# A change to a kernel

A Trainium2 kernel in raw Bass. Each change is traced through the code before it is run; then its result is given, and at the end why.

## The inputs

From the reference program:

~~~python
kernel_name = 'mk_prb_d1_jaxref_r4_7d77a6'
~~~

The reference program's inputs, by name, type and shape:

~~~text
L0_attn_queries: float32 [4, 1024, 256]
L0_attn_Wq: float32 [256, 1024]
L0_attn_Wkv: float32 [256, 2048]
L0_attn_Wout: float32 [1024, 256]
L0_attn_bout: float32 [256]
L0_ffn_w_gate: float32 [704, 256]
L0_ffn_w_up: float32 [704, 256]
L0_ffn_w_down: float32 [256, 704]
~~~

## The kernel

This version passes the check below. Parts that the changes do not touch are left out, as marked.

~~~python
from contextlib import ExitStack
import numpy as np
import concourse.bass as bass
from concourse import mybir
F32 = mybir.dt.float32
F32R = mybir.dt.float32r
I32 = mybir.dt.int32
ALU = mybir.AluOpType
ACT = mybir.ActivationFunctionType
AX = mybir.AxisListType
P = 128
BATCH, SEQ, D = 4, 1024, 256
HEADS, DH, ROT = 16, 64, 32
INNER = HEADS * DH
FF = 704
BLOCK16 = 16
TOK = BATCH * SEQ
TILES = TOK // P
DC = D // P
FT = -(-FF // P)
FPAD = FT * P
FH = FF // 2
PAIRS = INNER // P
STEPS = BATCH * PAIRS
QT = SEQ // P
WP = 3 * P
GRP = 4
GCOL = GRP * P
SCALE = DH ** -0.5
EPS = 1e-5
EXPONENT = 0x7F800000
ROUND_AT = 1.5 * 2.0 ** 22
TIE_DOWN = 1.0 + 2.0 ** -21
HI, LO = 0, 1
PARTS = ((HI, HI), (LO, HI), (HI, LO))
class Chain:
    def __init__(self, eng, sem):
        self.eng, self.sem, self.base, self.n = eng, sem, 0, 0
    def turn(self, base):
        self.base, self.n = base, 0
    def mark(self, ins):
        ins.then_inc(self.sem, 1)
        self.n += 1
    def wait(self):
        self.eng.wait_ge(self.sem, self.base + self.n)
    def link(self, ins, beside=None):
        self.mark(ins)
        if beside:
            beside()
        self.wait()
def blocks(ap):
    return ap.rearrange("p (n c) -> p n c", c=BLOCK16)
def spread(ap):
    return ap.unsqueeze(2).to_broadcast([P, ap.shape[1], BLOCK16])
def scale_steps(v, src, tmp):
    nb = src.shape[1] // BLOCK16
    amax, scale, inv = (a[:, 0:nb] for a in tmp[0:3])
# ... lines 58 to 63 left out
def block_scales(nc, chain, src, tmp, beside=()):
    for k, step in enumerate(scale_steps(nc.vector, src, tmp)):
        chain.link(step(), beside[k] if k < len(beside) else None)
def round_steps(v, m_v, src, dst, tmp):
    cols = src.shape[1]
    scale, inv = (a[:, 0:cols // BLOCK16] for a in tmp[1:3])
    y, m = (a[:, 0:cols] for a in tmp[3:5])
    return [
        lambda: v.tensor_tensor(blocks(y), blocks(src), spread(inv), ALU.mult),
        lambda: m_v.tensor_scalar(m.bitcast(I32), y.bitcast(I32), EXPONENT, None, ALU.bitwise_and),
        lambda: m_v.tensor_scalar(m, m, 1.0, ROUND_AT, ALU.max, ALU.mult),
        lambda: v.tensor_tensor(y, y, m, ALU.add),
        lambda: v.tensor_tensor(y, y, m, ALU.subtract),
        lambda: v.tensor_tensor(blocks(dst), blocks(y), spread(scale), ALU.mult),
    ]
def round_blocks(nc, chain, src, dst, tmp, beside=()):
    *steps, last = round_steps(nc.vector, nc.vector, src, dst, tmp)
    for k, step in enumerate(steps):
        chain.link(step(), beside[k] if k < len(beside) else None)
    return last()
SCALE_OPS = 4
X_OPS = SCALE_OPS + 2
H_OPS = SCALE_OPS + 3
def weights_part(nc, sb, psum, sem, io, kept):
# ... lines 88 to 94 left out
    scale = sb("scale", [P, FT * D // BLOCK16], F32)
# ... lines 96 to 103 left out
    tables_in, w_ff_in, x_in, wp_loaded = sem("tables_in"), [sem(f"w_ff_in{i}") for i in range(3)], sem("x_in"), [sem(f"wp_loaded{i}") for i in range(2)]
    pads, chain_s, quantised = sem("pads"), sem("w_chain"), sem("w_quantised")
# ... lines 106 to 109 left out
    wgT, wdT, x_all, mean, rstd = kept["wgT"], kept["wdT"], kept["x_all"], kept["mean"], kept["rstd"]
# ... lines 111 to 119 left out
    with nc.Block() as block:
        @block.sync
        def _(sp):
            full = FF // P
            for w, name in enumerate(("w_gate", "w_up")):
                rows = w_in[:, w, :].rearrange("p (t k) -> p t k", k=D)
                sp.dma_start(rows[:, 0:full, :],
                             io[name][0:full * P, :].rearrange("(t p) k -> p t k", p=P)).then_inc(w_ff_in[w], 16)
                sp.dma_start(rows[0:FF - full * P, full, :], io[name][full * P:FF, :]).then_inc(w_ff_in[w], 16)
            sp.dma_start(wd_in[:, :].rearrange("p (o k) -> p o k", o=DC)[:, :, 0:FF],
                         io["w_down"].rearrange("(o p) k -> p o k", p=P)).then_inc(w_ff_in[2], 16)
            sp.dma_start(ident[:, :], io["tables"][:, 0:P]).then_inc(tables_in, 16)
            sp.dma_start(x_all[:, :].rearrange("p (t d) -> p t d", d=D),
                         io["x"].rearrange("(t p) d -> p t d", p=P)).then_inc(x_in, 16)
            sp.dma_start(kept["bout"][:, :].rearrange("p (t d) -> p t d", d=D)[:, 0, :],
                         io["bout"].partition_broadcast(P)).then_inc(tables_in, 16)
            sp.dma_start(wo_in[:, :].rearrange("p (c n) -> p c n", c=PAIRS),
                         io["Wout"].rearrange("(c p) n -> p c n", p=P)).then_inc(wo_loaded, 16)
            for pr in range(PAIRS):
                u = pr % 2
                if pr >= 2:
                    sp.wait_ge(wp_low, pr - 1)
                sp.dma_start(wp_in[:, u, :], io["w_pairs"][pr]).then_inc(wp_loaded[u], 16)
                if pr >= 1:
                    sp.wait_ge(wp_low, pr)
                    sp.dma_start(io["wp_scratch"][pr - 1], wp_hl[:, 1 - u, :, :].bitcast(F32)).then_inc(wp_stored[1 - u], 16)
            sp.wait_ge(wp_low, PAIRS)
            sp.dma_start(io["wp_scratch"][PAIRS - 1], wp_hl[:, 1, :, :].bitcast(F32)).then_inc(wp_stored[1], 16)
            for u in range(2):
                sp.wait_ge(wp_stored[u], 16 * PAIRS // 2)
            sp.wait_ge(tables_in, 32)
        @block.gpsimd
        def _(pool):
            used, full = FF % P, FF // P
            nc.gpsimd.memset(w_in[used:P, :, full * D:FT * D], 0.0).then_inc(pads, 1)
            pool.wait_ge(pads, 1)
            nc.gpsimd.memset(wd_in[:, :].rearrange("p (o k) -> p o k", o=DC)[:, :, FF:FPAD], 0.0).then_inc(pads, 1)
            for pr in range(PAIRS):
                u = pr % 2
                pool.wait_ge(wp_high, pr + 1)
                nc.gpsimd.tensor_tensor(wp_hl[:, u, LO, :], wp_in[:, u, :], wp_hl[:, u, HI, :].bitcast(F32),
                                        ALU.subtract).then_inc(wp_low, 1)
            pool.wait_ge(wo_high, 1)
            nc.gpsimd.tensor_tensor(wo[:, LO, :], wo_in[:, :], wo[:, HI, :].bitcast(F32), ALU.subtract)
        @block.vector
        def _(dve):
            chain = Chain(dve, chain_s)
            def low_parts(n):
                dve.wait_ge(high_out, n + 1)
                for src, dst in outputs(n, *units[n]):
                    last = nc.vector.tensor_tensor(dst[LO], src, dst[HI].bitcast(F32), ALU.subtract)
                last.then_inc(low_out, 1)
            def statistics(k):
                if k == 0:
                    dve.wait_ge(x_in, 16)
                for t in range(GRP * k, GRP * (k + 1)):
                    nc.vector.bn_stats(stats[:, t, :], x_all[:, t * D:(t + 1) * D]).then_inc(stats_done, 1)
            dve.wait_ge(pads, 2)
            beside = [lambda k=k: statistics(k) for k in range(TILES // GRP)]
            for w in range(2):
                dve.wait_ge(w_ff_in[w], 32)
                block_scales(nc, chain, w_in[:, w, :], tmp)
                round_blocks(nc, chain, w_in[:, w, :], wq8[:, w, :], tmp).then_inc(quantised, 1)
                if w == 1:
                    low_parts(0)
                    low_parts(1)
            dve.wait_ge(w_ff_in[2], 16)
            block_scales(nc, chain, wd_in[:, :], tmp, beside[0:4])
            low_parts(2)
            low_parts(3)
            round_blocks(nc, chain, wd_in[:, :], wd8[:, :], tmp, beside[4:8]).then_inc(quantised, 1)
            dve.wait_ge(tables_in, 32)
            for t in range(1, GRP):
                nc.vector.tensor_copy(kept["bout"][:, t * D:(t + 1) * D], kept["bout"][:, 0:D])
            dve.wait_ge(stats_done, TILES)
            v = nc.vector
            even, odd = stats[:, :, 1], stats[:, :, 4]
            total, diff, spread, var, root = (a[:, :] for a in ln)
            chain.link(v.tensor_tensor(total, even, odd, ALU.add))
            chain.link(v.tensor_scalar(mean[:, :], total, 0.5, None, ALU.mult))
            chain.link(v.tensor_tensor(diff, even, odd, ALU.subtract))
            chain.link(v.tensor_tensor(spread, stats[:, :, 2], stats[:, :, 5], ALU.add))
            chain.link(v.scalar_tensor_tensor(out=diff, in0=diff, scalar=0.25, in1=diff, op0=ALU.mult, op1=ALU.mult))
            chain.link(v.scalar_tensor_tensor(out=var, in0=spread, scalar=1.0 / D, in1=diff, op0=ALU.mult, op1=ALU.add))
            v.tensor_scalar(var, var, EPS, None, ALU.add).then_inc(var_ready, 1)
            dve.wait_ge(sd_ready, 1)
            chain.link(v.reciprocal(root, root))
            chain.link(v.tensor_tensor(total, root, root, ALU.mult))
            chain.link(v.scalar_tensor_tensor(out=total, in0=total, scalar=-0.5, in1=var, op0=ALU.mult, op1=ALU.mult))
            chain.link(v.scalar_tensor_tensor(out=rstd[:, :], in0=total, scalar=1.5, in1=root, op0=ALU.add, op1=ALU.mult))
            for n in range(4, len(units)):
                low_parts(n)
        @block.scalar
        def _(act):
            def high_parts(n):
                act.wait_ge(turned, n + 1)
                for src, dst in outputs(n, *units[n]):
                    last = nc.scalar.activation(dst[HI], src, ACT.Copy)
                last.then_inc(high_out, 1)
            def high_pair(pr):
                u = pr % 2
                act.wait_ge(wp_loaded[u], 16 * (pr // 2 + 1))
                if pr >= 2:
                    act.wait_ge(wp_stored[u], 16 * (pr // 2))
                nc.scalar.activation(wp_hl[:, u, HI, :], wp_in[:, u, :], ACT.Copy).then_inc(wp_high, 1)
            for pairs, tiles in (((0, 1), (0, 1)), ((2, 3), (2, 3)), ((4, 5, 6, 7), ())):
                for pr in pairs:
                    high_pair(pr)
                for n in tiles:
                    high_parts(n)
            act.wait_ge(wo_loaded, 16)
            nc.scalar.activation(wo[:, HI, :], wo_in[:, :], ACT.Copy).then_inc(wo_high, 1)
            for n in range(4, len(units)):
                high_parts(n)
            act.wait_ge(var_ready, 1)
            nc.scalar.activation(ln[4][:, :], ln[3][:, :], ACT.Sqrt).then_inc(sd_ready, 1)
        @block.tensor
        def _(pe):
            pe.wait_ge(tables_in, 32)
            for n, (kind, w, c) in enumerate(units):
                pe.wait_ge(quantised, w + 1 if kind == "gu" else 3)
                if n >= 2:
                    pe.wait_ge(low_out, n - 1)
                dst = ps[n % 2]
                if kind == "gu":
                    for t in range(FT):
                        last = nc.tensor.transpose(dst[:, t * P:(t + 1) * P],
                                                   wq8[:, w, t * D + c * P:t * D + (c + 1) * P], ident[:, :])
                else:
                    for j in range(c, min(c + 4, FT)):
                        for o in range(DC):
                            at = (j - c) * D + o * P
                            last = nc.tensor.transpose(dst[:, at:at + P],
                                                       wd8[:, o * FPAD + j * P:o * FPAD + (j + 1) * P], ident[:, :])
                last.then_inc(turned, 1)
def ffn_part(nc, sb, psum, sem, io, kept):
    NG = TILES // GRP
    xn = sb("xn", [P, 2, GRP * D], F32)
# ... lines 258 to 263 left out
    xnT = sb("xnT", [P, GRP, 2, DC, P], F32R)
    xqT = sb("xqT", [P, GRP, 2, DC, P], F32R)
    sg = sb("sg", [P, FF], F32)
    h = sb("h", [P, FF], F32)
    hq = sb("hq", [P, FPAD], F32)
    hT = sb("hT", [P, 2, FT, P], F32R)
    xb = sb("xb", [P, 2, GRP * D], F32)
    res = sb("res", [P, 2, D], F32)
    turn = psum("turn", [P, 2 * 512], F32)
    x_ps = psum("x_ps", [P, 512], F32)
    gate_ps = psum("gate_ps", [P, 2, 512], F32)
    up_ps = psum("up_ps", [P, 2, 512], F32)
    down_ps = psum("down_ps", [P, 512], F32)
    chain_s, pool_chain = sem("f_chain"), sem("f_pool_chain")
    h_summed, h_rounded = sem("h_summed"), sem("h_rounded")
    pad_zero, first_ready = sem("pad_zero"), sem("first_ready")
    x_normed, x_steps, y_ready, group_ready = sem("x_normed"), sem("x_steps"), sem("y_ready"), sem("group_ready")
    x_turned, x_high, x_low = sem("x_turned"), sem("x_high"), sem("x_low")
    xn_stored = sem("xn_stored")
    bias_added = sem("bias_added")
    gate_up, silu_done, h_done, hq_ready = sem("gate_up"), sem("silu_done"), sem("h_done"), sem("hq_ready")
    h_turned, h_high, h_low, down_done = sem("h_turned"), sem("h_high"), sem("h_low"), sem("down_done")
    res_ready, res_stored = sem("res_ready"), [sem(f"res_stored{i}") for i in range(2)]
    x_all, mean, rstd, ident = kept["x_all"], kept["mean"], kept["rstd"], kept["ident"]
    wgT, wdT = kept["wgT"], kept["wdT"]
    def groups(eng, group):
        group(0, 0)
        group(1, 1)
        with eng.Fori(1, NG // 2 - 1) as n:
            group(n * 2, 0)
            group(n * 2 + 1, 1)
        group(NG - 2, 0)
        group(NG - 1, 1)
    def ahead(g, k):
        return type(g) is not int or g + k < NG
    def h_tmp(t):
        return tmp[0], scales[:, t % 2, :], *tmp[2:]
    def x_parts(t):
        for to, c0 in ((xnT, 0), (xqT, 2 * P)):
            yield to[:, t], x_ps[:, c0:c0 + 2 * P].rearrange("p (c n) -> p c n", c=DC)
    with nc.Block() as block:
        @block.vector
        def _(dve):
            chain = Chain(dve, chain_s)
            def x_step(g, u, k):
                if k == 0:
                    dve.wait_ge(x_normed, g)
                else:
                    dve.wait_ge(x_steps, X_OPS * (g - 1) + k)
                if k == SCALE_OPS:
                    dve.wait_ge(y_ready, g)
                steps = (scale_steps(nc.vector, xn[:, u, :], xtmp)
                         + round_steps(nc.gpsimd, nc.vector, xn[:, u, :], xq[:, u, :], xtmp)[1:3])
                steps[k]().then_inc(x_steps, 1)
            def normalise(g, u, t):
                if t == 0:
                    if not (type(g) is int and g < 2):
                        dve.wait_ge(x_turned, GRP * (g - 1))
                        dve.wait_ge(group_ready, g - 1)
                at = g * GRP + t
                ins = nc.vector.tensor_scalar(
                    xn[:, u, t * D:(t + 1) * D], x_all[:, bass.ds(at * D, D)], mean[:, bass.ds(at, 1)],
                    rstd[:, bass.ds(at, 1)], ALU.subtract, ALU.mult)
                if t == GRP - 1 and not (type(g) is int and g == 0):
                    ins.then_inc(x_normed, 1)
                return ins
            def low_x(n, t, i):
                if i == 0:
                    dve.wait_ge(x_high, n + 1)
                to, src = list(x_parts(t))[i]
                ins = nc.vector.tensor_tensor(to[:, LO], src, to[:, HI].bitcast(F32), ALU.subtract)
                if i == 1:
                    ins.then_inc(x_low, 1)
            def low_h(n):
                dve.wait_ge(h_high, n + 1)
                nc.vector.tensor_tensor(hT[:, LO, :, :], turn[:, 0:FPAD].rearrange("p (c n) -> p c n", c=FT),
                                        hT[:, HI, :, :].bitcast(F32), ALU.subtract).then_inc(h_low, 1)
            def add_rest(g, u, t):
                dve.wait_ge(down_done, g * GRP + t + 1)
                dve.wait_ge(bias_added, g + 1)
                if not (type(g) is int and g * GRP + t < 2):
                    dve.wait_ge(res_stored[t % 2], 16 * (g * 2 + t // 2))
                nc.vector.tensor_tensor(res[:, t % 2, :], down_ps[:, 0:D], xb[:, u, t * D:(t + 1) * D],
                                        ALU.add).then_inc(res_ready, 1)
            def group(g, u):
                chain.turn(first_ops + g * GRP * H_OPS)
                for t in range(GRP):
                    n = g * GRP + t
                    early = type(n) is int and n < 2
                    later = []
                    if t == 0 and ahead(g, 2):
                        for tile in range(GRP):
                            normalise(g + 2, u, tile)
                        later = [lambda k=k: x_step(g + 2, u, k) for k in range(SCALE_OPS)]
                    if t == 2 and ahead(g, 2):
                        later = [lambda k=k: x_step(g + 2, u, k) for k in range(SCALE_OPS, X_OPS)]
                    dve.wait_ge(silu_done, n + 1)
                    nc.vector.tensor_tensor(h[:, :].rearrange("p (a n) -> p a n", a=2),
                                            sg[:, :].rearrange("p (a n) -> p a n", a=2),
                                            up_ps[:, :, 0:FH], ALU.mult).then_inc(h_done, 1)
                    dve.wait_ge(h_done, n + 1)
                    block_scales(nc, chain, h[:, :], h_tmp(t), later)
                    if not early:
                        low_h(n - 2)
                    if not (type(n) is int and n == 0):
                        dve.wait_ge(hq_ready, n)
                    scaled, masked, bounded, summed, _, _ = round_steps(nc.vector, nc.vector, h[:, :], hq[:, 0:FF], h_tmp(t))
                    for step in (scaled, masked, bounded):
                        chain.link(step())
                    summed().then_inc(h_summed, 1)
                    if ahead(g, 1):
                        for i in range(2):
                            low_x(n + GRP, t, i)
                    if t >= 2:
                        add_rest(g, u, t - 2)
                    elif not early:
                        add_rest(g - 1, 1 - u, GRP + t - 2)
            nc.vector.memset(hq[:, FF:FPAD], 0.0).then_inc(pad_zero, 1)
            for t in range(GRP):
                chain.mark(normalise(0, 0, t))
            chain.wait()
            block_scales(nc, chain, xn[:, 0, :], tmp)
            round_blocks(nc, chain, xn[:, 0, :], xq[:, 0, :], tmp).then_inc(first_ready, 1)
            first_ops = chain.n
            for t in range(GRP):
# ... lines 389 to 391 left out
            for t in range(GRP):
                for i in range(2):
                    low_x(t, t, i)
            groups(dve, group)
            for t in (GRP - 2, GRP - 1):
                low_h(TILES - GRP + t)
                add_rest(NG - 1, 1, t)
        @block.gpsimd
        def _(pool):
            chain = Chain(pool, pool_chain)
            def x_steps_of(g, u):
                scaled, _, _, added, rounded, last = round_steps(nc.gpsimd, nc.vector, xn[:, u, :], xq[:, u, :], xtmp)
                def scale():
                    pool.wait_ge(x_steps, X_OPS * (g - 1) + SCALE_OPS)
                    scaled().then_inc(y_ready, 1)
                def add_and_subtract():
                    chain.turn((g - 1) * 2)
                    pool.wait_ge(x_steps, X_OPS * g)
                    chain.link(added())
                    chain.link(rounded())
                return scale, add_and_subtract, lambda: last().then_inc(group_ready, 1)
            def round_h(n, t):
                *_, rounded, last = round_steps(nc.gpsimd, nc.vector, h[:, :], hq[:, 0:FF], h_tmp(t))
                pool.wait_ge(h_summed, n + 1)
                rounded().then_inc(h_rounded, 1)
                if not (type(n) is int and n == 0):
                    pool.wait_ge(h_turned, n)
                pool.wait_ge(h_rounded, n + 1)
                last().then_inc(hq_ready, 1)
            def bias(g, u):
                nc.gpsimd.tensor_tensor(xb[:, u, :], x_all[:, bass.ds(g * GRP * D, GRP * D)], kept["bout"][:, :],
                                        ALU.add).then_inc(bias_added, 1)
            def group(g, u):
                x_work = x_steps_of(g + 2, u) if ahead(g, 2) else (None,) * 3
                for t in range(GRP):
                    if t == GRP - 1 and ahead(g, 1) and not (type(g) is int and g == 0):
                        pool.wait_ge(res_ready, g * GRP)
                    if t and x_work[t - 1]:
                        x_work[t - 1]()
                    if t == GRP - 1 and ahead(g, 1):
                        bias(g + 1, 1 - u)
                    round_h(g * GRP + t, t)
            for work in x_steps_of(1, 1):
                work()
            bias(0, 0)
            groups(pool, group)
        @block.scalar
        def _(act):
            def high_x(n, t):
                act.wait_ge(x_turned, n + 1)
                if t == 0 and not (type(n) is int and n == 0):
                    act.wait_ge(xn_stored, 4 * n)
                for to, src in x_parts(t):
                    ins = nc.scalar.activation(to[:, HI], src, ACT.Copy)
                ins.then_inc(x_high, 1)
            def high_h(n):
                act.wait_ge(h_turned, n + 1)
                if not (type(n) is int and n == 0):
                    act.wait_ge(down_done, n)
                nc.scalar.activation(hT[:, HI, :, :], turn[:, 0:FPAD].rearrange("p (c n) -> p c n", c=FT),
                                     ACT.Copy).then_inc(h_high, 1)
            def silu(n):
                act.wait_ge(gate_up, n + 1)
                if not (type(n) is int and n == 0):
                    act.wait_ge(h_done, n)
                nc.scalar.activation(sg[:, :].rearrange("p (a n) -> p a n", a=2), gate_ps[:, :, 0:FH],
                                     ACT.Silu).then_inc(silu_done, 1)
            def group(g, u):
                for t in range(GRP):
                    n = g * GRP + t
                    if t + 1 < GRP or ahead(g, 1):
                        silu(n + 1)
                    if ahead(g, 1):
                        high_x(n + GRP, t)
                    if not (type(n) is int and n == 0):
                        high_h(n - 1)
            for t in range(GRP):
                high_x(t, t)
            silu(0)
            groups(act, group)
            high_h(TILES - 1)
        @block.tensor
        def _(pe):
            def turn_x(n, u, t):
                if not (type(n) is int and n == 0):
                    pe.wait_ge(x_low, n)
                for i, src in enumerate((xn, xq)):
                    for c in range(DC):
                        ins = nc.tensor.transpose(x_ps[:, (DC * i + c) * P:(DC * i + c + 1) * P],
                                                  src[:, u, t * D + c * P:t * D + (c + 1) * P], ident[:, :])
                ins.then_inc(x_turned, 1)
            def gate_and_up(n, t):
                pe.wait_ge(x_low, n + 1)
                for w, ps in enumerate((gate_ps, up_ps)):
                    if not (type(n) is int and n == 0):
                        pe.wait_ge(h_done if w else silu_done, n)
                    for a in range(2):
                        k = 0
# ... lines 490 to 501 left out
            def down(n):
                pe.wait_ge(h_low, n + 1)
                if not (type(n) is int and n == 0):
                    pe.wait_ge(res_ready, n)
                k = 0
                for hs, ws in PARTS:
                    for j in range(FT):
                        ins = nc.tensor.matmul(down_ps[:, 0:D], hT[:, hs, j, :], wdT[:, ws, j * D:(j + 1) * D],
                                               start=k == 0, stop=k == 3 * FT - 1)
                        k += 1
                ins.then_inc(down_done, 1)
            def group(g, u):
                for t in range(GRP):
                    n = g * GRP + t
                    if t + 1 < GRP or ahead(g, 1):
                        gate_and_up(n + 1, (t + 1) % GRP)
                    if ahead(g, 1):
                        if t == 0:
                            pe.wait_ge(group_ready, g + 1)
                        turn_x(n + GRP, 1 - u, t)
                    if not (type(n) is int and n < 2):
                        down(n - 2)
                    if not (type(n) is int and n == 0):
                        turn_h(n - 1)
# ... lines 526 to 535 left out
        def _(sp):
            def store_x(g):
                sp.wait_ge(x_low, (g + 1) * GRP)
                sp.dma_start(io["xn_scratch"][bass.ds(g * GRP, GRP)].rearrange("t p n -> p t n"),
                             xnT[:, :, :, :, :].rearrange("p t h c n -> p t (h c n)").bitcast(F32)).then_inc(xn_stored, 16)
            def group(g, more):
                for t in range(GRP):
                    n = g * GRP + t
                    if more and t == GRP - 2:
                        store_x(g + 1)
                    sp.wait_ge(res_ready, n + 1)
                    sp.dma_start(io["part_scratch"][bass.ds(n, 1)].rearrange("t p n -> p (t n)"),
                                 res[:, t % 2, :]).then_inc(res_stored[t % 2], 16)
            store_x(0)
            with sp.Fori(0, NG - 1) as g:
                group(g, True)
            group(NG - 1, False)
            sp.wait_ge(xn_stored, 16 * NG)
            for u in range(2):
                sp.wait_ge(res_stored[u], 16 * TILES // 2)
def misc_table():
    table = {}
    def job(name, s, k):
        table[name, s, k] = len(table)
# ... lines 560 to 574 left out
ROUNDS = 8
K0, K1, Q0, Q1 = 0, 1, 2, 3
CHUNK_ROUND = {1: K0, 2: K1, 3: Q0, 5: Q1}
SLOTS = 8
UNITS = 2 * QT
HALVES = 2 * STEPS
def attention_part(nc, sb, psum, sem, io, kept):
# ... lines 582 to 615 left out
    tables_in, cleared = sem("a_tables_in"), sem("cleared")
# ... lines 617 to 629 left out
    def scoring(s):
        return 0 <= s < STEPS
    def adds_before(half):
        return half * (QT - 1)
    with nc.Block() as block:
# ... lines 635 to 701 left out
            def turn_max(s, half):
                begin("turn", s, half)
                pe.wait_ge(max_done, 2 * s + half + 1)
                nc.tensor.transpose(misc_ps[:, 0:P], max_cols[half][:, :], ident[:, :]).then_inc(misc_done, 1)
# ... lines 706 to 770 left out
            def combine(s, half):
                dve.wait_ge(half_maxed, s * UNITS + (half + 1) * QT)
                cols = max_cols[half][:, :].rearrange("p (h n) -> p h n", h=2)[:, :, 0:GRP]
                nc.vector.tensor_reduce(cols, half_max[:, half, :, :, :], axis=AX.X, op=ALU.min).then_inc(max_done, 1)
# ... lines 775 to 804 left out
            def normalise(half):
                b = half % 2
                dve.wait_ge(inv_spread[b], 32 * (half // 2 + 1))
                dve.wait_ge(o_copied, half + 1)
                if half >= 2:
                    dve.wait_ge(o_stored[b], 16 * (half // 2))
                nc.vector.tensor_tensor(o_norm[b][:, :], o_raw[b][:, :], inv_rows[b][:, :], ALU.mult).then_inc(normed, 1)
# ... lines 812 to 842 left out
        def _(pool):
            def add_rotated(s, chunk):
                n = 4 * s + chunk
                a = n % 2
                pool.wait_ge(shuffle_done, n + 1)
                if n >= 2:
                    pool.wait_ge(lo_done, n - 1)
                nc.gpsimd.tensor_tensor(turned[a][:, :], straight[a][:, :], shuffled[a][:, :], ALU.add).then_inc(turn_done, 1)
            def add_tile(n):
                half, kt = divmod(n, QT)
                if kt == 0:
                    return
                b = half % 2
                pool.wait_ge(exp_done, n + 1)
                if kt == 1:
                    if half >= 2:
                        pool.wait_ge(misc_done, job["sum", half // 2 - 1, b] + 1)
                    first = prob[(n - 1) % SLOTS][:, :, :]
                else:
                    pool.wait_ge(added, adds_before(half) + kt - 1)
                    first = acc[b][:, :, :]
                nc.gpsimd.tensor_tensor(acc[b][:, :, :], first, prob[n % SLOTS][:, :, :], ALU.add).then_inc(added, 1)
            for s in range(-2, STEPS + 1):
                for r in range(ROUNDS):
                    if scoring(s):
                        add_tile(s * UNITS + 2 * r)
                    if r - 1 in CHUNK_ROUND and scoring(s + 2):
                        add_rotated(s + 2, CHUNK_ROUND[r - 1])
                    if scoring(s):
                        add_tile(s * UNITS + 2 * r + 1)
        @block.scalar
        def _(act):
# ... lines 875 to 897 left out
            def copy_o(half):
                act.wait_ge(pv_done, (half + 1) * QT)
                if half >= 2:
                    act.wait_ge(normed, half - 1)
                nc.scalar.activation(o_raw[half % 2][:, :], o_ps[:, :], ACT.Copy).then_inc(o_copied, 1)
            def copy_sums(half):
                act.wait_ge(misc_done, job["sum", half // 2, half % 2] + 1)
                if half >= 2:
                    act.wait_ge(sum_stored, 16 * (half - 1))
                nc.scalar.activation(sum_rows[half % 2][:, :], misc_ps[:, :], ACT.Copy).then_inc(sums_copied, 1)
            for s in range(-2, STEPS + 1):
                for r in range(ROUNDS):
# ... lines 910 to 927 left out
        def _(sp):
            def load_wqk(s):
# ... lines 930 to 932 left out
                sp.dma_start(wqk[s % 2][:, :, :, :].rearrange("p h c n -> p (h c) n").bitcast(F32),
                             io["wp_scratch"][s % PAIRS].rearrange("p h (c n) -> p (h c) n", c=DC)[:, :, 0:2 * P]).then_inc(wqk_loaded[s % 2], 16)
            def load_wv(group):
                if group >= 2:
                    sp.wait_ge(misc_done, job["v", 2 * group - 3, 1] + 1)
                for j in range(2):
                    sp.dma_start(wv[group % 2][:, :, :, j, :].rearrange("p h c n -> p (h c) n").bitcast(F32),
                                 io["wp_scratch"][(2 * group + j) % PAIRS].rearrange("p h (c n) -> p (h c) n", c=DC)[:, :, 2 * P:3 * P]).then_inc(wv_loaded[group % 2], 16)
            def load_x(b, half):
                if b:
# ... lines 943 to 945 left out
                sp.dma_start(xT[:, 4 * half:4 * half + 4, :, :, :].rearrange("p t h c n -> p t (h c n)").bitcast(F32),
                             io["xn_scratch"][at:at + 4].rearrange("t p n -> p t n")).then_inc(x_loaded[half], 16)
            def store_sums(half):
                b = half % 2
# ... lines 950 to 953 left out
            def spread_inverse(half):
# ... lines 955 to 958 left out
                for head in range(2):
                    sp.dma_start(inv_rows[b][head * DH:(head + 1) * DH, :],
                                 io["inv_scratch"][b, head].partition_broadcast(DH)).then_inc(inv_spread[b], 16)
            def store_o(half):
                s, b = divmod(half, 2)
# ... lines 964 to 966 left out
            load_x(0, 0)
            sp.dma_start(rope[:, :, :].rearrange("p c n -> p (c n)"), io["tables"][:, P:P + 2 * SEQ]).then_inc(tables_in, 16)
            load_x(0, 1)
            sp.dma_start(own[:, :], io["tables"][:, P + 2 * SEQ:]).then_inc(tables_in, 16)
            load_wv(0)
            load_wqk(1)
# ... lines 973 to 994 left out
                sp.wait_ge(o_stored[b], 16 * STEPS)
def output_part(nc, sb, psum, sem, io, kept):
    wo = kept["wo"]
    o_in = [sb(f"o_in{i}", [P, PAIRS, GCOL], F32) for i in range(2)]
    o_hl = [sb(f"o_hl{i}", [P, 2, PAIRS, GCOL], F32R) for i in range(2)]
    rest = [sb(f"rest{i}", [P, GRP, D], F32) for i in range(2)]
    out = [sb(f"out{i}", [P, GRP, D], F32) for i in range(2)]
    ps = [psum(f"out_ps{i}", [P, 512], F32) for i in range(4)]
    o_loaded = [sem(f"o_loaded{i}") for i in range(2)]
    rest_loaded = [sem(f"rest_loaded{i}") for i in range(2)]
    o_high, o_low, mult_done, out_ready = sem("oh"), sem("ol"), sem("mult_done"), sem("out_ready")
    stored = [sem(f"stored{i}") for i in range(2)]
    def turns(eng, step):
        for u in range(2):
            step(0, u, True)
        with eng.Fori(1, BATCH) as b:
            for u in range(2):
                step(b, u, False)
    with nc.Block() as block:
        @block.sync
        def _(sp):
            def load(b, u, first):
                if not first:
                    sp.wait_ge(o_low, GRP * (b * 2 + u - 1))
                sp.dma_start(o_in[u][:, :, :], io["o_scratch"][bass.ds(b * PAIRS, PAIRS), :, u * GCOL:(u + 1) * GCOL]
                             .rearrange("s p n -> p s n")).then_inc(o_loaded[u], 16)
                if not first:
                    sp.wait_ge(out_ready, GRP * (b * 2 + u - 1))
                sp.dma_start(rest[u][:, :, :], io["part_scratch"][bass.ds((b * 2 + u) * GRP, GRP)]
                             .rearrange("t p n -> p t n")).then_inc(rest_loaded[u], 16)
            def store(b, u):
                sp.wait_ge(out_ready, GRP * (b * 2 + u + 1))
                sp.dma_start(io["out"][bass.ds((b * 2 + u) * GRP, GRP)].rearrange("t p n -> p t n"),
                             out[u][:, :, :]).then_inc(stored[u], 16)
            load(0, 0, True)
            load(0, 1, True)
            with sp.Fori(0, BATCH - 1) as b:
                for u in range(2):
                    load(b + 1, u, False)
                    store(b, u)
            store(BATCH - 1, 0)
            store(BATCH - 1, 1)
            for u in range(2):
                sp.wait_ge(stored[u], 16 * BATCH)
        @block.scalar
        def _(act):
            def step(b, u, first):
                act.wait_ge(o_loaded[u], 16 * (b + 1))
                if not first:
                    act.wait_ge(mult_done, GRP * (b * 2 + u - 1))
                for t in range(GRP):
                    nc.scalar.activation(o_hl[u][:, HI, :, t * P:(t + 1) * P], o_in[u][:, :, t * P:(t + 1) * P],
                                         ACT.Copy).then_inc(o_high, 1)
            turns(act, step)
        @block.vector
        def _(dve):
            def split(n, u):
                for t in range(GRP):
                    cols = slice(t * P, (t + 1) * P)
                    dve.wait_ge(o_high, n * GRP + t + 1)
                    nc.vector.tensor_tensor(o_hl[u][:, LO, :, cols], o_in[u][:, :, cols],
                                            o_hl[u][:, HI, :, cols].bitcast(F32), ALU.subtract).then_inc(o_low, 1)
            def sums(b, u, first):
                dve.wait_ge(rest_loaded[u], 16 * (b + 1))
                if not first:
                    dve.wait_ge(stored[u], 16 * b)
                for t in range(GRP):
                    dve.wait_ge(mult_done, (b * 2 + u) * GRP + t + 1)
                    nc.vector.tensor_tensor(out[u][:, t, :], ps[t][:, 0:D], rest[u][:, t, :], ALU.add).then_inc(out_ready, 1)
            split(0, 0)
            split(1, 1)
            sums(0, 0, True)
            split(2, 0)
            sums(0, 1, True)
            split(3, 1)
            sums(1, 0, False)
            with dve.Fori(2, BATCH) as b:
                split(b * 2, 0)
                sums(b - 1, 1, False)
                split(b * 2 + 1, 1)
                sums(b, 0, False)
            sums(BATCH - 1, 1, False)
        @block.tensor
        def _(pe):
            def step(b, u, first):
                for t in range(GRP):
                    pe.wait_ge(o_low, (b * 2 + u) * GRP + t + 1)
                    if not (first and u == 0):
                        pe.wait_ge(out_ready, (b * 2 + u - 1) * GRP + t + 1)
                    k = 0
                    for os, ws in PARTS:
                        for c in range(PAIRS):
                            ins = nc.tensor.matmul(ps[t][:, 0:D], o_hl[u][:, os, c, t * P:(t + 1) * P],
                                                   wo[:, ws, c * D:(c + 1) * D], start=k == 0, stop=k == 3 * PAIRS - 1)
                            k += 1
                    ins.then_inc(mult_done, 1)
            turns(pe, step)
def build(nc, io):
    with ExitStack() as whole:
        def keep(name, shape, dt):
            return whole.enter_context(nc.sbuf_tensor(name, shape, dt))
        def sem(name):
            return whole.enter_context(nc.semaphore(name))
        kept = {
            "ident": keep("ident", [P, P], F32),
            "wo": keep("wo", [P, 2, PAIRS * D], F32R),
        }
        def part(body):
            with ExitStack() as ctx:
                body(nc,
                     lambda name, shape, dt: ctx.enter_context(nc.sbuf_tensor(name, shape, dt)),
                     lambda name, shape, dt: ctx.enter_context(nc.psum_tensor(name, shape, dt)),
                     sem, io, kept)
        with ExitStack() as early:
            def hold(name, shape, dt):
                kept[name] = early.enter_context(nc.sbuf_tensor(name, shape, dt))
            hold("bout", [P, GRP * D], F32)
            hold("x_all", [P, TILES * D], F32)
            hold("mean", [P, TILES], F32)
            hold("rstd", [P, TILES], F32)
            hold("wgT", [P, 2, DC, 2, FF], F32R)
            hold("wdT", [P, 2, FT * D], F32R)
            part(weights_part)
            part(ffn_part)
        part(attention_part)
        part(output_part)
def shape_constants():
# ... lines 1122 to 1132 left out
def kernel(L0_attn_queries, L0_attn_Wq, L0_attn_Wkv, L0_attn_Wout, L0_attn_bout, L0_ffn_w_gate, L0_ffn_w_up, L0_ffn_w_down):
    import concourse.bacc as bacc
    from concourse.bass_utils import run_bass_kernel_spmd
    def by_pair(w):
        return np.asarray(w).reshape(DC, P, PAIRS, P).transpose(2, 1, 0, 3)
# ... lines 1138 to 1151 left out
    io = {k[len("in_"):]: nc.dram_tensor(k, a.shape, F32, kind="ExternalInput").ap() for k, a in arrays.items()}
    io["out"] = nc.dram_tensor("out", (TILES, P, D), F32, kind="ExternalOutput").ap()
    io["wp_scratch"] = nc.dram_tensor("wp_scratch", (PAIRS, P, 2, DC * WP), F32).ap()
    io["xn_scratch"] = nc.dram_tensor("xn_scratch", (TILES, P, 2 * DC * P), F32).ap()
    io["part_scratch"] = nc.dram_tensor("part_scratch", (TILES, P, D), F32).ap()
    io["o_scratch"] = nc.dram_tensor("o_scratch", (STEPS, P, SEQ), F32).ap()
    io["sum_scratch"] = nc.dram_tensor("sum_scratch", (2, 2, GCOL), F32).ap()
    io["inv_scratch"] = nc.dram_tensor("inv_scratch", (2, 2, GCOL), F32).ap()
# ... lines 1160 to 1163 left out
~~~

## The check

Each version is built for the chip and then run in the instruction-level simulator with its race detector on. The run must end, and the outputs must be finite and agree with the reference within bounds. A version can fail by a data race, a semaphore race, a deadlock, NaN or inf, wrong values, a read of memory that it has not written, or a refusal by the build. The simulator fills memory that was never written with NaN and refuses most reads of bytes that still belong to an earlier tile. The race detector takes semaphore waits and drains, with what follows from them, as order. Queue order serves between TensorE's matmuls and transposes, except in the row-tile case below; on another engine it does not order a compute instruction's write after an earlier compute instruction's read, whatever the distance. It also counts as data races, when nothing orders them, two engines on one PSUM bank and 32-partition quadrant, reads included; two matmuls from different row tiles of one tiling mode into one bank and quadrant; and two Pool instructions in which different Q7 cores both read or both write the same 16 partitions, the cores being counted from each operand's start partition. A wait on an engine's compute instruction covers its earlier compute instructions. Most reads of SBUF or PSUM bytes last written under another tensor's name are refused, padding included.

## Change 1, to the kernel above

~~~diff
--- before.py
+++ after.py
@@ -131,8 +131,6 @@
             sp.dma_start(ident[:, :], io["tables"][:, 0:P]).then_inc(tables_in, 16)
             sp.dma_start(x_all[:, :].rearrange("p (t d) -> p t d", d=D),
                          io["x"].rearrange("(t p) d -> p t d", p=P)).then_inc(x_in, 16)
-            sp.dma_start(kept["bout"][:, :].rearrange("p (t d) -> p t d", d=D)[:, 0, :],
-                         io["bout"].partition_broadcast(P)).then_inc(tables_in, 16)
             sp.dma_start(wo_in[:, :].rearrange("p (c n) -> p c n", c=PAIRS),
                          io["Wout"].rearrange("(c p) n -> p c n", p=P)).then_inc(wo_loaded, 16)
             for pr in range(PAIRS):
@@ -147,7 +145,7 @@
             sp.dma_start(io["wp_scratch"][PAIRS - 1], wp_hl[:, 1, :, :].bitcast(F32)).then_inc(wp_stored[1], 16)
             for u in range(2):
                 sp.wait_ge(wp_stored[u], 16 * PAIRS // 2)
-            sp.wait_ge(tables_in, 32)
+            sp.wait_ge(tables_in, 16)
         @block.gpsimd
         def _(pool):
             used, full = FF % P, FF // P
@@ -188,9 +186,7 @@
             low_parts(2)
             low_parts(3)
             round_blocks(nc, chain, wd_in[:, :], wd8[:, :], tmp, beside[4:8]).then_inc(quantised, 1)
-            dve.wait_ge(tables_in, 32)
-            for t in range(1, GRP):
-                nc.vector.tensor_copy(kept["bout"][:, t * D:(t + 1) * D], kept["bout"][:, 0:D])
+            dve.wait_ge(tables_in, 16)
             dve.wait_ge(stats_done, TILES)
             v = nc.vector
             even, odd = stats[:, :, 1], stats[:, :, 4]
@@ -207,6 +203,8 @@
             chain.link(v.tensor_tensor(total, root, root, ALU.mult))
             chain.link(v.scalar_tensor_tensor(out=total, in0=total, scalar=-0.5, in1=var, op0=ALU.mult, op1=ALU.mult))
             chain.link(v.scalar_tensor_tensor(out=rstd[:, :], in0=total, scalar=1.5, in1=root, op0=ALU.add, op1=ALU.mult))
+            dve.wait_ge(chain_s, chain.n)
+            v.scalar_tensor_tensor(out=kept["shift"][:, :], in0=mean[:, :], scalar=-1.0, in1=rstd[:, :], op0=ALU.mult, op1=ALU.mult)
             for n in range(4, len(units)):
                 low_parts(n)
         @block.scalar
@@ -235,7 +233,7 @@
             nc.scalar.activation(ln[4][:, :], ln[3][:, :], ACT.Sqrt).then_inc(sd_ready, 1)
         @block.tensor
         def _(pe):
-            pe.wait_ge(tables_in, 32)
+            pe.wait_ge(tables_in, 16)
             for n, (kind, w, c) in enumerate(units):
                 pe.wait_ge(quantised, w + 1 if kind == "gu" else 3)
                 if n >= 2:
@@ -267,7 +265,6 @@
     h = sb("h", [P, FF], F32)
     hq = sb("hq", [P, FPAD], F32)
     hT = sb("hT", [P, 2, FT, P], F32R)
-    xb = sb("xb", [P, 2, GRP * D], F32)
     res = sb("res", [P, 2, D], F32)
     turn = psum("turn", [P, 2 * 512], F32)
     x_ps = psum("x_ps", [P, 512], F32)
@@ -280,20 +277,14 @@
     x_normed, x_steps, y_ready, group_ready = sem("x_normed"), sem("x_steps"), sem("y_ready"), sem("group_ready")
     x_turned, x_high, x_low = sem("x_turned"), sem("x_high"), sem("x_low")
     xn_stored = sem("xn_stored")
-    bias_added = sem("bias_added")
     gate_up, silu_done, h_done, hq_ready = sem("gate_up"), sem("silu_done"), sem("h_done"), sem("hq_ready")
     h_turned, h_high, h_low, down_done = sem("h_turned"), sem("h_high"), sem("h_low"), sem("down_done")
     res_ready, res_stored = sem("res_ready"), [sem(f"res_stored{i}") for i in range(2)]
     x_all, mean, rstd, ident = kept["x_all"], kept["mean"], kept["rstd"], kept["ident"]
     wgT, wdT = kept["wgT"], kept["wdT"]
     def groups(eng, group):
-        group(0, 0)
-        group(1, 1)
-        with eng.Fori(1, NG // 2 - 1) as n:
-            group(n * 2, 0)
-            group(n * 2 + 1, 1)
-        group(NG - 2, 0)
-        group(NG - 1, 1)
+        for g in range(NG):
+            group(g, g % 2)
     def ahead(g, k):
         return type(g) is not int or g + k < NG
     def h_tmp(t):
@@ -316,15 +307,11 @@
                          + round_steps(nc.gpsimd, nc.vector, xn[:, u, :], xq[:, u, :], xtmp)[1:3])
                 steps[k]().then_inc(x_steps, 1)
             def normalise(g, u, t):
-                if t == 0:
-                    if not (type(g) is int and g < 2):
-                        dve.wait_ge(x_turned, GRP * (g - 1))
-                        dve.wait_ge(group_ready, g - 1)
                 at = g * GRP + t
                 ins = nc.vector.tensor_scalar(
-                    xn[:, u, t * D:(t + 1) * D], x_all[:, bass.ds(at * D, D)], mean[:, bass.ds(at, 1)],
-                    rstd[:, bass.ds(at, 1)], ALU.subtract, ALU.mult)
-                if t == GRP - 1 and not (type(g) is int and g == 0):
+                    xn[:, u, t * D:(t + 1) * D], x_all[:, at * D:(at + 1) * D], mean[:, at:at + 1],
+                    rstd[:, at:at + 1], ALU.subtract, ALU.mult)
+                if t == GRP - 1 and g:
                     ins.then_inc(x_normed, 1)
                 return ins
             def low_x(n, t, i):
@@ -338,13 +325,6 @@
                 dve.wait_ge(h_high, n + 1)
                 nc.vector.tensor_tensor(hT[:, LO, :, :], turn[:, 0:FPAD].rearrange("p (c n) -> p c n", c=FT),
                                         hT[:, HI, :, :].bitcast(F32), ALU.subtract).then_inc(h_low, 1)
-            def add_rest(g, u, t):
-                dve.wait_ge(down_done, g * GRP + t + 1)
-                dve.wait_ge(bias_added, g + 1)
-                if not (type(g) is int and g * GRP + t < 2):
-                    dve.wait_ge(res_stored[t % 2], 16 * (g * 2 + t // 2))
-                nc.vector.tensor_tensor(res[:, t % 2, :], down_ps[:, 0:D], xb[:, u, t * D:(t + 1) * D],
-                                        ALU.add).then_inc(res_ready, 1)
             def group(g, u):
                 chain.turn(first_ops + g * GRP * H_OPS)
                 for t in range(GRP):
@@ -352,8 +332,6 @@
                     early = type(n) is int and n < 2
                     later = []
                     if t == 0 and ahead(g, 2):
-                        for tile in range(GRP):
-                            normalise(g + 2, u, tile)
                         later = [lambda k=k: x_step(g + 2, u, k) for k in range(SCALE_OPS)]
                     if t == 2 and ahead(g, 2):
                         later = [lambda k=k: x_step(g + 2, u, k) for k in range(SCALE_OPS, X_OPS)]
@@ -374,10 +352,6 @@
                     if ahead(g, 1):
                         for i in range(2):
                             low_x(n + GRP, t, i)
-                    if t >= 2:
-                        add_rest(g, u, t - 2)
-                    elif not early:
-                        add_rest(g - 1, 1 - u, GRP + t - 2)
             nc.vector.memset(hq[:, FF:FPAD], 0.0).then_inc(pad_zero, 1)
             for t in range(GRP):
                 chain.mark(normalise(0, 0, t))
@@ -395,7 +369,6 @@
             groups(dve, group)
             for t in (GRP - 2, GRP - 1):
                 low_h(TILES - GRP + t)
-                add_rest(NG - 1, 1, t)
         @block.gpsimd
         def _(pool):
             chain = Chain(pool, pool_chain)
@@ -418,22 +391,14 @@
                     pool.wait_ge(h_turned, n)
                 pool.wait_ge(h_rounded, n + 1)
                 last().then_inc(hq_ready, 1)
-            def bias(g, u):
-                nc.gpsimd.tensor_tensor(xb[:, u, :], x_all[:, bass.ds(g * GRP * D, GRP * D)], kept["bout"][:, :],
-                                        ALU.add).then_inc(bias_added, 1)
             def group(g, u):
                 x_work = x_steps_of(g + 2, u) if ahead(g, 2) else (None,) * 3
                 for t in range(GRP):
-                    if t == GRP - 1 and ahead(g, 1) and not (type(g) is int and g == 0):
-                        pool.wait_ge(res_ready, g * GRP)
                     if t and x_work[t - 1]:
                         x_work[t - 1]()
-                    if t == GRP - 1 and ahead(g, 1):
-                        bias(g + 1, 1 - u)
                     round_h(g * GRP + t, t)
             for work in x_steps_of(1, 1):
                 work()
-            bias(0, 0)
             groups(pool, group)
         @block.scalar
         def _(act):
@@ -444,6 +409,19 @@
                 for to, src in x_parts(t):
                     ins = nc.scalar.activation(to[:, HI], src, ACT.Copy)
                 ins.then_inc(x_high, 1)
+            def normalise(g, u):
+                act.wait_ge(x_turned, GRP * (g - 1))
+                act.wait_ge(group_ready, g - 1 if type(g) is int and g == 2 else g - 2)
+                for t in range(GRP):
+                    at = g * GRP + t
+                    ins = nc.scalar.activation(xn[:, u, t * D:(t + 1) * D], x_all[:, bass.ds(at * D, D)], ACT.Identity,
+                                               bias=kept["shift"][:, bass.ds(at, 1)], scale=rstd[:, bass.ds(at, 1)])
+                ins.then_inc(x_normed, 1)
+            def copy_rest(g, t):
+                act.wait_ge(down_done, g * GRP + t + 1)
+                if not (type(g) is int and g * GRP + t < 2):
+                    act.wait_ge(res_stored[t % 2], 16 * (g * 2 + t // 2))
+                nc.scalar.activation(res[:, t % 2, :], down_ps[:, 0:D], ACT.Copy).then_inc(res_ready, 1)
             def high_h(n):
                 act.wait_ge(h_turned, n + 1)
                 if not (type(n) is int and n == 0):
@@ -463,13 +441,22 @@
                         silu(n + 1)
                     if ahead(g, 1):
                         high_x(n + GRP, t)
+                    if t >= 2:
+                        copy_rest(g, t - 2)
+                    elif not (type(n) is int and n < 2):
+                        copy_rest(g - 1, GRP + t - 2)
                     if not (type(n) is int and n == 0):
                         high_h(n - 1)
+                if ahead(g, 3):
+                    normalise(g + 3, 1 - u)
             for t in range(GRP):
                 high_x(t, t)
+            normalise(2, 0)
             silu(0)
             groups(act, group)
+            copy_rest(NG - 1, GRP - 2)
             high_h(TILES - 1)
+            copy_rest(NG - 1, GRP - 1)
         @block.tensor
         def _(pe):
             def turn_x(n, u, t):
@@ -998,10 +985,13 @@
     o_in = [sb(f"o_in{i}", [P, PAIRS, GCOL], F32) for i in range(2)]
     o_hl = [sb(f"o_hl{i}", [P, 2, PAIRS, GCOL], F32R) for i in range(2)]
     rest = [sb(f"rest{i}", [P, GRP, D], F32) for i in range(2)]
+    x_in = [sb(f"out_x{i}", [P, GRP, D], F32) for i in range(2)]
+    bout = sb("bout", [P, D], F32)
     out = [sb(f"out{i}", [P, GRP, D], F32) for i in range(2)]
     ps = [psum(f"out_ps{i}", [P, 512], F32) for i in range(4)]
     o_loaded = [sem(f"o_loaded{i}") for i in range(2)]
     rest_loaded = [sem(f"rest_loaded{i}") for i in range(2)]
+    bout_in, x_added, rest_ready = sem("bout_in"), sem("x_added"), sem("rest_ready")
     o_high, o_low, mult_done, out_ready = sem("oh"), sem("ol"), sem("mult_done"), sem("out_ready")
     stored = [sem(f"stored{i}") for i in range(2)]
     def turns(eng, step):
@@ -1022,11 +1012,14 @@
                     sp.wait_ge(out_ready, GRP * (b * 2 + u - 1))
                 sp.dma_start(rest[u][:, :, :], io["part_scratch"][bass.ds((b * 2 + u) * GRP, GRP)]
                              .rearrange("t p n -> p t n")).then_inc(rest_loaded[u], 16)
+                sp.dma_start(x_in[u][:, :, :], io["x"][bass.ds((b * 2 + u) * GRP * P, GRP * P), :]
+                             .rearrange("(t p) d -> p t d", p=P)).then_inc(rest_loaded[u], 16)
             def store(b, u):
                 sp.wait_ge(out_ready, GRP * (b * 2 + u + 1))
                 sp.dma_start(io["out"][bass.ds((b * 2 + u) * GRP, GRP)].rearrange("t p n -> p t n"),
                              out[u][:, :, :]).then_inc(stored[u], 16)
             load(0, 0, True)
+            sp.dma_start(bout[:, :], io["bout"].partition_broadcast(P)).then_inc(bout_in, 16)
             load(0, 1, True)
             with sp.Fori(0, BATCH - 1) as b:
                 for u in range(2):
@@ -1046,6 +1039,17 @@
                     nc.scalar.activation(o_hl[u][:, HI, :, t * P:(t + 1) * P], o_in[u][:, :, t * P:(t + 1) * P],
                                          ACT.Copy).then_inc(o_high, 1)
             turns(act, step)
+        @block.gpsimd
+        def _(pool):
+            def step(b, u, first):
+                pool.wait_ge(rest_loaded[u], 32 * (b + 1))
+                n = b * 2 + u
+                nc.gpsimd.tensor_tensor(x_in[u][:, :, :], x_in[u][:, :, :], bout[:, :].unsqueeze(1).to_broadcast([P, GRP, D]),
+                                        ALU.add).then_inc(x_added, 1)
+                pool.wait_ge(x_added, n + 1)
+                nc.gpsimd.tensor_tensor(rest[u][:, :, :], rest[u][:, :, :], x_in[u][:, :, :], ALU.add).then_inc(rest_ready, 1)
+            pool.wait_ge(bout_in, 16)
+            turns(pool, step)
         @block.vector
         def _(dve):
             def split(n, u):
@@ -1055,7 +1059,7 @@
                     nc.vector.tensor_tensor(o_hl[u][:, LO, :, cols], o_in[u][:, :, cols],
                                             o_hl[u][:, HI, :, cols].bitcast(F32), ALU.subtract).then_inc(o_low, 1)
             def sums(b, u, first):
-                dve.wait_ge(rest_loaded[u], 16 * (b + 1))
+                dve.wait_ge(rest_ready, b * 2 + u + 1)
                 if not first:
                     dve.wait_ge(stored[u], 16 * b)
                 for t in range(GRP):
@@ -1108,10 +1112,10 @@
         with ExitStack() as early:
             def hold(name, shape, dt):
                 kept[name] = early.enter_context(nc.sbuf_tensor(name, shape, dt))
-            hold("bout", [P, GRP * D], F32)
             hold("x_all", [P, TILES * D], F32)
             hold("mean", [P, TILES], F32)
             hold("rstd", [P, TILES], F32)
+            hold("shift", [P, TILES], F32)
             hold("wgT", [P, 2, DC, 2, FF], F32R)
             hold("wdT", [P, 2, FT * D], F32R)
             part(weights_part)
~~~

### Trace

**1. The diff in order.**
- weights, sync: the `bout` DMA goes; `tables_in` waits fall from 32 to 16 on SP, DVE and PE.
- weights, vector: the `bout` copies go; `kept["shift"]` is written from `mean` and `rstd`.
- ffn: `xb`, `bias_added` and Pool's `bias` go; `groups` is unrolled over NG = 8.
- ffn, vector: `normalise` loses its waits on `x_turned` and `group_ready` and its calls for group 2 and later; `add_rest` goes.
- ffn, scalar: new `normalise(g, u)` (writes `xn`, increments `x_normed`) and `copy_rest` (reads `down_ps`, writes `res`, increments `res_ready`).
- output: `x_in`, `bout`, three semaphores, two Pool adds; `sums` waits on `rest_ready`.
- build: `bout` out, `shift` [P, 32] in.

**2. `tables_in`.** One DMA now increments it, that of `ident`, so 16 is its full count. All three printed weights waits say 16. Attention uses its own `a_tables_in`. Closed.

**3. `shift`.** It reads `mean` and `rstd`, both finished through `chain.link`; the base there is 0, so `wait_ge(chain_s, chain.n)` is the count just reached. Its reader is ACT in the next Block, as with the last `wo` LO write on Pool, which also carries no increment and is read in a later part. The [P, 1] pointer operands of the activation are legal: the Trainium skill's ScalarE page gives scale and bias as immediates or per-partition pointers. x·rstd − mean·rstd is the same value up to fp32 rounding.

**4. `copy_rest`.** Can ACT read `down_ps` while PE writes it? `down(n)` waits `res_ready >= n`, which ACT increments after reading tile n−1, and ACT waits `down_done >= n+1`. For `res`, tile 2 waits `res_stored[0] >= 16`, tile 31 waits `res_stored[1] >= 16*15 = 240`, that is, tiles 1, 3, ..., 29 stored. PSUM still totals 8 banks. Closed.

**5. Deadlock through ACT's new order.** In ACT iteration n, `copy_rest` of tile n−2 needs `down(n-2)`, which needs `low_h(n-2)`, which needs `high_h(n-2)` from iteration n−1. At the end of group g, `normalise(g+3)` needs `x_turned >= 4(g+2)`, met by PE's last `turn_x` in group g, and `group_ready >= g+1`, which PE itself awaited at t = 0 of that group. At the tail, `copy_rest` of tile 30 stands before `high_h(31)`; `down(30)` needs only `high_h(30)`. The printed lines show no cycle.

**6. `xn` overwritten by ACT.** For g = 3, buffer 1 held group 1. `x_turned >= 8` covers PE's transposes of groups 0 and 1; `group_ready >= 1` covers Pool's and DVE's reads of group 1. For g = 2, `x_turned >= 4` covers group 0. So for `xn` itself, g−2 is enough. `x_normed` first gets DVE's increment for group 1; ACT's follows `group_ready >= 1`, hence comes after it.

**7. What else did the removed DVE wait guard?** The removed line is `dve.wait_ge(group_ready, g - 1)`, executed by DVE before `x_step(g, ...)`. The shared scratch is `xtmp`, named without a `u` index in `scale_steps(nc.vector, xn[:, u, :], xtmp)` and in Pool's `round_steps(..., xtmp)`. Both take `scale` from `tmp[1]`. Pool's last step, `blocks(dst), blocks(y), spread(scale)`, reads that scale and increments `group_ready`. The DVE scale steps of the next group write the same bytes. Is that write still after that read?

**8. g' = 2.** DVE waits `x_normed >= 2`, and ACT's `normalise(2, 0)` waits `group_ready >= 1`, because of the special case `g - 1 if ... g == 2`. Pool's last step of group 1 is therefore ordered before DVE overwrites `scale`. Fine.

**9. g' = 3.** DVE runs `x_step(3, 1, 0..3)` in group 1, t = 0, n = 4. Pool's last step for group 2 runs as `x_work[2]` in Pool group 0, t = 3, after `round_h(2)` and before `round_h(3)`; it makes `group_ready` 2. What does DVE know by then?
- `x_normed >= 3`: ACT waited `x_turned >= 8` and `group_ready >= g-2 = 1`. That is group 1 only.
- `silu_done >= 5`: ACT's `silu(4)` follows `gate_and_up(4)`, in PE iteration 3. PE's `group_ready >= 2` wait stands in group 1 at t = 0, after `gate_and_up(5)`, which itself needs `h_done >= 5`; `silu(4)` carries nothing from it.
- DVE's latest `hq_ready` wait was for 3 in iteration 3, which is `round_h(2)`, before Pool's last step.
- `hq_ready >= 4` (`round_h(3)`), which would cover it, comes after `block_scales(..., later)` in iteration 4.
- ACT's `high_h(2)` before `normalise(3)` reaches only `round_h(2)` through `h_turned >= 3`.
- `y_ready` is awaited by `x_step` only at `k == SCALE_OPS`, after the four scale steps.
- The `x_steps` waits in k = 1..3 concern DVE's own increments.

No path reaches `group_ready >= 2`.

**10. Are the bytes the same?** The body of `scale_steps` is left out, as is the allocation of `xtmp`; yet its head names `amax, scale, inv` as `tmp[0:3]`, and `round_steps` consumes `scale` and `inv` from `tmp[1:3]` for each group, so those four steps must write `scale`. The same `xtmp` serves both parities. Pool reads and DVE writes it with nothing ordering them. In elapsed time Pool may well be finished, but elapsed time is no order. The same gap returns for g' = 4 to 7.

**11. Other uses of `xtmp`.** DVE's write of m at k = 4 waits `y_ready >= g'`, issued by Pool after its last step of group g'−1, so it is covered. Pool's new y write follows `round_h(4)`, whose `h_summed` comes from DVE after `hq_ready >= 4`; covered too. Only the scale steps are bare.

**12. `hT` and `xnT`.** `low_h` waits `h_high`, behind ACT's `down_done` wait; `low_x` waits `x_high`, behind `x_turned` and `xn_stored`. These do not need the removed DVE waits.

**13. Output part.** Two DMAs per turn give 32(b+1) on `rest_loaded[u]`. Pool's second add waits `x_added >= n+1`. A reload waits `out_ready`, which follows `rest_ready` and so both adds. `bout` is awaited at 16. The buffers sum to roughly 138 KiB, far below the limit. The Pool operands are SBUF. Clean.

**14. Weighing.** No hang, unwritten read or numeric fault shows. The one fault found is the unordered overwrite of `scale` in `xtmp` by DVE against Pool's last rounding read, first at group 3. It is absent from the ordering on every schedule, so the race detector should report it. The remaining doubt lies in the unprinted allocation and `scale_steps` body. The forecast is a data race.

Verdict before the run: it fails with a data race (chance of passing: 10 in 100).

### Result

The version failed with a data race.

~~~text
RaceCondition: Single-core race (core 0)
WRITE(x_scale) without proper synchronization with prior op READ(x_scale) which is Pool instruction #30, but this WRITE is only synchronized with Pool instructions through #29.
Prior Instruction I-1276 :  PL TensorTensor out=[dt.float32@xq_set:[[2048, 128], [1, 1024]]] in=[dt.float32@x_y_set:[[1024, 128], [1, 1024]], dt.float32@x_scale_set:[[64, 128], [1, 64], [0, 16]]] op=AluOpType.mult  update:S[group_ready]++1
Current Instruction I-525 : DVE TensorScalarPtr wait:S[x_steps]>=13 out=[dt.float32@x_scale_set:[[64, 128], [1, 64]]] in=[dt.float32@x_amax_set:[[64, 128], [1, 64]], 0.16666666666666666, 0.000000000001] op0=AluOpType.mult reverse0=False op1=AluOpType.max reverse1=False apply_transpose=False is_tensor_scalar_addr=False is_scalar_tensor_tensor=False is_tensor_tensor_scan=False negate_second_output=False  update:S[x_steps]++1
~~~

## Trying a fix

Step 9 found it: `wait:S[x_steps]>=13` is `x_step(3, 1, 1)`, whose write of `x_scale` misses Pool instruction #30, group 2's `last()`. A repair can give DVE `group_ready >= g - 1`; waiting before `k == 0` covers every scale step and leaves ACT's sufficient `xn` wait alone.

~~~diff
--- before.py
+++ after.py
@@ -300,4 +300,6 @@
                 if k == 0:
                     dve.wait_ge(x_normed, g)
+                    if g >= 2:
+                        dve.wait_ge(group_ready, g - 1)
                 else:
                     dve.wait_ge(x_steps, X_OPS * (g - 1) + k)
~~~

For groups 2 to 7 the scale writes now follow Pool's last read. No cycle appears: group g-1's `last()` precedes `round_h(4*(g-2)-1)` in Pool's queue, and DVE has issued that tile's `h_summed` before it waits. The next `group_ready` increment depends on DVE's later `x_steps`, so the count is safe. No space changes. The remaining risk is a fault hidden by the early stop, in ACT's new order, the output part or left-out lines. Chance of passing: 85 in 100.

The patched version passed the check.

The pass bears out the cause; the patched version was not run on a chip. The patch cures the fault and keeps the change. It gives up overlap of `k == 0` with Pool's read; `g - 1` for every group in ACT's `normalise` is another place for the wait; that was not run. At g = 2, `round_h(4*(g-2)-1)` names no tile: group 1's steps run in Pool's prologue, and ACT already supplied that order.

## Why change 1 failed

In the passing kernel, DVE's own `normalise` ran `dve.wait_ge(group_ready, g - 1)` before these steps, which guarded the single `xtmp` as well as `xn`.

The deciding rule is in the check: only semaphore waits and drains, with what follows from them, order two engines. The Trainium skill's overview likewise calls unsynchronised access by independent engines a real hazard. A chip could round group 2 with group 3's scales if Pool ran late; not run.

The trace in hindsight. The forecast was right. Step 9 decided it and holds; step 7 had set the question from the removed wait. Step 10 inferred from parameter names that the left-out body of `scale_steps` writes `scale`, and that `xtmp` has one copy; the message bears this out with `x_scale`. Step 9's chain through `high_h(2)` rests on the left-out `turn_h`. The patched version keeps the ACT order of step 5, the two adds of step 13 and the rest of the change, so in the simulator those doubts are settled.

To carry over. When a wait is removed, moved to another engine or loosened to suit one tile, check which other buffers, such as single-buffered scratch, it also guarded on the old engine, and whether another wait still gives that order. Recount each later group, since the first may have its own stricter wait.
